# A change to a kernel

A Trainium2 kernel in raw Bass. Each change is traced through the code before it is run; then its result is given, and at the end why.

## The inputs

The reference program's inputs, by name, type and shape:

~~~text
L0_attn_x: float32 [4, 512, 128]
L0_attn_ln_g: float32 [128]
L0_attn_ln_b: float32 [128]
L0_attn_mh_g: float32 [8, 64]
L0_attn_mh_b: float32 [8, 64]
L0_attn_W_up_l: float32 [256, 128]
L0_attn_b_up_l: float32 [256]
L0_attn_W_up_r: float32 [512, 128]
L0_attn_b_up_r: float32 [512]
L0_attn_W_down: float32 [128, 512]
L0_attn_b_down: float32 [128]
L0_attn_conv_w: float32 [4]
L0_attn_conv_b: float32 []
L0_attn_W_skip: float32 [512, 256]
L0_attn_b_skip: float32 [512]
L0_attn_W_i: float32 [8, 256]
L0_attn_b_i: float32 [8]
L0_attn_W_f: float32 [8, 256]
L0_attn_b_f: float32 [8]
L0_attn_W_o: float32 [512, 256]
L0_attn_b_o: float32 [512]
L0_attn_W_q: float32 [512, 256]
L0_attn_b_q: float32 [512]
L0_attn_W_k: float32 [512, 256]
L0_attn_b_k: float32 [512]
L0_attn_W_v: float32 [512, 256]
L0_attn_b_v: float32 [512]
L0_ffn_w_router: float32 [128, 8]
L0_ffn_w1: float32 [8, 128, 512]
L0_ffn_b1: float32 [8, 512]
L0_ffn_w2: float32 [8, 512, 128]
L0_ffn_b2: float32 [8, 128]
~~~

## The kernel

This version passes the check below. Parts that the changes do not touch are left out, as marked.

~~~python
import math
from contextlib import ExitStack
import concourse.bass as bass
from concourse import mybir
F32 = mybir.dt.float32
F32R = mybir.dt.float32r
BF16 = mybir.dt.bfloat16
I32 = mybir.dt.int32
U32 = mybir.dt.uint32
ALU = mybir.AluOpType
ACT = mybir.ActivationFunctionType
AX_X = mybir.AxisListType.X
P = 128
D = 128
# ... lines 15 to 17 left out
S = NC * P
NE = 8
F = 512
# ... lines 21 to 23 left out
SLOT = D + 1
SHARE = SLOT + D
SLOT1 = SHARE + 1
RING = 4
H = 8
HD = 64
HID = H * HD
NP_ = H // 2
EARLY = NT - 4
AHEAD = 5
AMID = 6
REGION = NT
# ... lines 36 to 41 stand in the diff
for _n, _w in (("ident", 128), ("tri", 128), ("ones", 128), ("fill", 23), ("token", 16), ("rev", 8), ("thr", 16),
               ("blk", 24), ("reset16", 128), ("mask", 512), ("sel", 1024), ("decl", 128), ("decr", 4), ("reset", 512)):
    CONST[_n] = (_at, _w)
    _at += _w
# ... lines 46 to 54 left out
class Steps:
    def __init__(self, eng, sem):
        self.eng, self.sem, self.base, self.n = eng, sem, 0, 0
    def did(self, ins):
        ins.then_inc(self.sem, 1)
        self.n += 1
    def do(self, ins):
        self.did(ins)
        self.eng.wait_ge(self.sem, self.base + self.n)
    def settle(self):
        self.eng.wait_ge(self.sem, self.base + self.n)
    def loop(self, i, per):
        self.before = self.base + self.n
# ... lines 68 to 71 left out
def macaron(nc, x, consts, colpack, rowpack, w_router, w1, w2, b2, wul, wult, wurt, wqt, wkt, wskt, wvt, wot,
# ... lines 73 to 77 left out
    by_token = nc.dram_tensor("by_token", [NT * P + NBLK * P, D], F32, kind="Internal").ap()
    with ExitStack() as ctx:
        def sb(name, shape, dt=F32):
            return ctx.enter_context(nc.sbuf_tensor(name, shape, dt))
        def sem(name):
            return ctx.enter_context(nc.semaphore(name))
        bank = [ctx.enter_context(nc.psum_tensor(f"bank{i}", [P, 512], F32)) for i in range(8)]
        with ExitStack() as first:
            def whole(name, shape):
                return first.enter_context(nc.sbuf_tensor(name, shape, F32))
            W2 = whole("W2", [P, NE, FC, D])
# ... lines 89 to 95 left out
        with ExitStack() as second:
            second.enter_context(nc.sbuf_tensor("BEFORE_XN1", [P, NE * FC * D + 4 * HID], F32))
# ... lines 98 to 105 left out
        X = sb("X", [P, NT, D])
# ... lines 107 to 119 left out
        WDT = sb("WDT", [P, FC, D])
# ... lines 121 to 135 left out
        def col(name, i=0, lo=0, hi=P):
            return COLS[lo:hi, COL[name] + i:COL[name] + i + 1]
# ... lines 138 to 142 left out
        LNA = sb("LNA", [P, 8, NT])
# ... lines 144 to 165 left out
        HT = sb("HT", [P, 2, FC, P])
        YB = sb("YB", [P, RING, D])
        QKT = sb("QKT", [P, 8, 512])
        QT, KT = QKT[:, 0:4, :], QKT[:, 4:8, :]
# ... lines 170 to 176 stand in the diff
        TH = XNT[:, 2:4, :]
        TIF = sb("TIF", [P, 2, P])
        F15 = sb("F15", [P, P])
        FL = sb("FL", [P, 2, P])
# ... lines 181 to 188 left out
        GM = sb("GM", [P, 2, NC * NP_])
# ... lines 190 to 192 left out
        CMASK, ROWM, PICK = sb("CMASK", [P, NC]), sb("ROWM", [P, NC * NP_]), sb("PICK", [P, NC, H])
# ... lines 194 to 196 left out
        DEC = sb("DEC", [P, NC, NP_])
        MINB = sb("MINB", [P, NC, NP_])
        E1 = sb("E1", [P, NP_, P])
        QS = sb("QS", [P, NP_, P])
        KW = sb("KW", [P, 2, H, HD])
        VX = sb("VX", [P, 2, H, HD + 1])
        RTH = sb("RTH", [P, HID])
        xn_flat = XN0[:, :, :].rearrange("p t w -> p (t w)")
        OT = xn_flat[:, 0:2 * HID].rearrange("p (i n) -> p i n", i=2)
# ... lines 206 to 209 left out
        def x_at(f, t):
            return XN1[:, t, SLOT:SHARE] if f == 1 and t >= NT - 2 else X[:, t, :]
# ... lines 212 to 215 left out
        H2 = w1r_flat[:, 0:HID].rearrange("p (h d) -> p h d", h=H)
        SQ = w1r_flat[:, HID:2 * HID].rearrange("p (h d) -> p h d", h=H)
        CS = sb("CS", [P, NP_, HD + 1])
        DN = sb("DN", [P, 2, 2, NP_])
        HS = sb("HS", [P, 4, H])
# ... lines 221 to 223 left out
        CREDIT = sb("CREDIT", [1, 13])
        x_loaded = [sem(f"x_loaded_{q}") for q in range(4)]
        first_loaded, consts_loaded, cols_loaded = sem("first_loaded"), sem("consts_loaded"), sem("cols_loaded")
        ffn_loaded, folds_loaded, attn_loaded = sem("ffn_loaded"), sem("folds_loaded"), sem("attn_loaded")
        router_sum, router_ready = sem("router_sum"), sem("router_ready")
        cleared, constants_cast = sem("cleared"), sem("constants_cast")
        counted, picks_ready, ones_made = sem("counted"), sem("picks_ready"), sem("ones_made")
        bif_scaled, bif_full, carry_ready = sem("bif_scaled"), sem("bif_full"), sem("carry_ready")
        fill_made = sem("fill_made")
        slots_filled = [sem(f"slots_filled_{f}") for f in range(2)]
        dve_step, pool_step = sem("dve_step"), sem("pool_step")
        def per_ffn(name):
            return [sem(f"{name}_{f}") for f in range(2)]
        def per_ffn_ring(name, n=RING):
            return [[sem(f"{name}_{f}_{i}") for i in range(n)] for f in range(2)]
# ... lines 239 to 243 left out
        scattered_early, roots_ready = sem("scattered_early"), sem("roots_ready")
        x_copied, share_ready = [sem(f"x_copied_{i}") for i in range(2)], sem("share_ready")
        experts_ready = sem("experts_ready")
# ... lines 247 to 251 left out
        y_loaded, ffn_done = [sem(f"y_loaded_{q}") for q in range(4)], sem("ffn_done")
        folds_ready, fold_full, folds_split = sem("folds_ready"), sem("fold_full"), sem("folds_split")
        skip_bias_ready = sem("skip_bias_ready")
        attn_consts = sem("attn_consts")
# ... lines 256 to 261 stand in the diff
        rth_ready, m3_ready = sem("rth_ready"), sem("m3_ready")
        dm_full, dm_free, st_full, pt_ready = sem("dm_full"), sem("dm_free"), sem("st_full"), sem("pt_ready")
# ... lines 264 to 269 stand in the diff
        NB_ = bank[6:8]
        EARLY_LOGITS, EARLY_RANKS = PJ[1], PJ[0]
        LATE_LOGITS, LATE_RANKS = bank[6], bank[7]
        PJ_USES = ["z", "x0", "x1", "v0", "o0", "gates", "r0", "q0", "q1", "q2", "q3", "k0", "k1", "k2", "k3", "s0",
# ... lines 274 to 276 left out
        def pj_uses(b):
            return LAST_USES if isinstance(b, int) and b == NB - 1 else PJ_USES
        TR_USES = ["k0", "k1", "u0", "k2", "u1", "o0", "d0", "u2", "o1", "d1", "o2", "d2", "o3", "d3"]
# ... lines 280 to 284 left out
        def pj_read_at(b, use):
            return pj_free[pj_bank(use)], b * (NPJ // 2) + pj_uses(b).index(use) // 2 + 2
# ... lines 287 to 294 left out
        def tr_read_at(b, use):
            return tr_free, tr_at(b, use) + 1
# ... lines 297 to 311 left out
        GROUPS = [[(0, NT // 2), (NT // 2, NT)], [(0, NT - 4), (NT - 4, NT)]]
        TAIL = NBLK // RING * RING
        @block.sync
        def _(sp):
            for q in range(4):
                sp.dma_start(X[:, 4 * q:4 * q + 4, :], x_v[:, 4 * q:4 * q + 4, :]).then_inc(x_loaded[q], 16)
# ... lines 318 to 330 left out
            for f in range(2):
                if f == 1:
# ... lines 333 to 338 left out
                    sp.wait_ge(*tr_read_at(NB - 2, "d3"))
                    sp.dma_start(XN1[:, 0:EARLY, SLOT:SHARE], X[:, 0:EARLY, :]).then_inc(x_copied[0], 16)
                    sp.dma_start(W2[:, :, :, :], w2).then_inc(w2_loaded, 16)
                    sp.wait_ge(*tr_read_at(NB - 1, "d1"))
                    sp.dma_start(XN1[:, EARLY:NT - 2, SLOT:SHARE], X[:, EARLY:NT - 2, :]).then_inc(x_copied[1], 16)
# ... lines 344 to 347 left out
                def load_block(k, j, row):
                    sp.dma_start(XBS[f][:, j, :], slots[f][bass.ds(row, P), :]).then_inc(xb_loaded[f][j], 16)
# ... lines 350 to 362 left out
                first = [row_of(j) for j in range(RING)]
# ... lines 364 to 379 left out
        def _(pool):
            g = nc.gpsimd
            step = Steps(pool, pool_step)
# ... lines 383 to 398 left out
            def rstd(f, group):
                lo, hi = GROUPS[f][group]
                pool.wait_ge(var_ready[f], group + 1)
                g.tensor_tensor(LNA[:, 5, lo:hi], LNA[:, 4, lo:hi], MHALF[:, lo:hi], ALU.pow).then_inc(rstd_ready[f], 1)
# ... lines 403 to 408 left out
            def ffn(f):
                if f == 0:
                    pool.wait_ge(first_loaded, 32)
                    g.tensor_copy(FILL[:, :, D], const("fill")).then_inc(fill_made, 1)
# ... lines 413 to 421 left out
                else:
# ... lines 423 to 425 left out
                    pool.wait_ge(*tr_read_at(NB - 1, "d3"))
# ... lines 427 to 438 left out
            def norms(b):
                pool.wait_ge(a_var, 2 * b + 1)
                g.tensor_tensor(LA[:, 7, :], LA[:, 5, :], MHALF[:, 0:4], ALU.pow).then_inc(a_rstd, 1)
                pool.wait_ge(a_var, 2 * b + 2)
                g.tensor_tensor(LA[:, 6, :], LA[:, 4, :], MHALF[:, 0:4], ALU.pow).then_inc(a_rstd, 1)
            def roots(b, c):
                pool.wait_ge(hvar_ready, b * NC + c + 1)
                g.tensor_tensor(HS[:, 3, :], HS[:, 2, :], MHALF[:, 0:H], ALU.pow).then_inc(roots_ready, 1)
# ... lines 447 to 477 left out
        def _(act):
# ... lines 479 to 481 left out
            def xn_channels(f, q):
# ... lines 483 to 491 left out
                a.activation(XNT[:, q, :], bank[q % 2][:, :], ACT.Copy).then_inc(done, 1)
            def layer_norm(f, group):
                act.wait_ge(shift_ready[f], group + 1)
                for t in range(*GROUPS[f][group]):
# ... lines 496 to 499 left out
                    a.activation(XN[f][:, t, 0:D], x_at(f, t), ACT.Identity, scale=LNA[:, 5, t:t + 1],
                                 bias=LNA[:, 6, t:t + 1]).then_inc(xn_ready[f], 1)
            def exponentials(f, lo, hi):
                act.wait_ge(shifted[f], 2 if lo else 1)
                a.activation(EX[:, lo:hi, :], EX[:, lo:hi, :], ACT.Exp).then_inc(exp_ready[f], 1)
# ... lines 505 to 507 left out
            def copy_w1(k, e):
# ... lines 509 to 513 left out
                a.activation(B2R[:, k % RING, :], B2[:, e, :], ACT.Copy)
                a.activation(W1R[:, k % 2, :], W1[:, e, :], ACT.Copy).then_inc(w1_copied[1], 1)
            experts = []
            def ffn(f):
# ... lines 518 to 525 left out
                if f == 0:
# ... lines 527 to 531 left out
                    a.activation(IDB[:, :], ident, ACT.Copy)
                    a.activation(TRIB[:, :], const("tri"), ACT.Copy)
                    a.activation(ONESB[:, :], const("ones"), ACT.Copy)
                    a.activation(MASKB[:, :], const("mask"), ACT.Copy)
                    act.wait_ge(picks_ready, 1)
                    a.activation(SELQ[:, :, :].rearrange("p c (h s) -> p (c h) s", h=H),
                                 PICK[:, :, :].rearrange("p c h -> p (c h)").unsqueeze(2).to_broadcast([P, NC * H, P]),
                                 ACT.Copy).then_inc(constants_cast, 1)
                    act.wait_ge(fold_full, 2)
                    a.activation(WCH[:, :], bank[5][:, 0:256], ACT.Copy).then_inc(w_high, 1)
                    act.wait_ge(fold_full, 4)
                    act.wait_ge(skip_bias_ready, 1)
                    for high, i in ((WURH, 6), (WVH, 7), (WOH, 4)):
                        a.activation(high[:, :], bank[i][:, :], ACT.Copy).then_inc(w_high, 1)
                def x_block(k, j):
                    act.wait_ge(xbt_full[f], k + 1)
                    a.activation(XBT[:, j % 2, :], bank[j % 2][:, 0:P], ACT.Copy).then_inc(xbt_copied[f], 1)
                def relu(k, j):
                    act.wait_ge(h_full[f], 2 * k + 1)
                    for c in range(2 + f):
                        ins = a.activation(HT[:, j % 2, c, :], bank[2 + j % 2][:, c * P:(c + 1) * P], ACT.Relu,
                                           bias=W1R[:, j % 2, F + c:F + c + 1])
                    ins.then_inc(relu_act[f], 1)
                def turn(k, j, n):
                    if not (isinstance(k, int) and k + 2 >= NBLK):
                        x_block(k + 2, (j + 2) % RING)
                    if not (isinstance(k, int) and k + 1 >= NBLK):
                        relu(k + 1, (j + 1) % RING)
                    if f == 1 and isinstance(k, int) and k + 3 < AHEAD:
                        copy_w1(k + 3, experts[k + 3])
                x_block(0, 0)
                x_block(1, 1)
                relu(0, 0)
# ... lines 565 to 570 stand in the diff
            def head_silu(b):
                act.wait_ge(xc_ready, b + 1)
                for j in range(2):
                    act.wait_ge(*pj_full_at(b, f"x{j}"))
                    i = pj_bank(f"x{j}")
                    a.activation(YH[:, j, :], PJ[i][:, :], ACT.Identity, scale=0.5, bias=HBX[:, j:j + 1])\
                     .then_inc(pj_free[i], 1)
                act.wait_ge(*pj_read_at(b, "x0"))
                act.wait_ge(*pj_read_at(b, "x1"))
                a.activation(TH, YH, ACT.Tanh).then_inc(tanh_ready, 1)
            def round_xc(b):
                act.wait_ge(xc_ready, b + 2)
                a.activation(XCH[:, :, :], XC[:, :, :], ACT.Copy).then_inc(xc_high, 1)
            def head_gates(b):
                act.wait_ge(*pj_full_at(b, "gates"))
                i = pj_bank("gates")
                a.activation(TIF[:, 1, :], PJ[i][:, P:2 * P], ACT.Tanh, scale=1.0 / CAP, bias=BIF[:, 1:2])
                a.activation(TIF[:, 0, :], PJ[i][:, 0:P], ACT.Tanh, scale=1.0 / CAP, bias=BIF[:, 0:1])\
                 .then_inc(pj_free[i], 1)
            def head_qk(b, m):
# ... lines 591 to 593 left out
                a.activation(QKT[:, m, :], PJ[i][:, :], ACT.Identity, bias=col("bq", m)).then_inc(pj_free[i], 1)
            def head_columns(b):
                act.wait_ge(*dm_full_at(b, "columns"))
                cols = DM[:, 0:2 * P].rearrange("p (i c r) -> p i c r", i=2, c=NC)
                per_chunk = DM[:, 2 * P:2 * P + 2 * NC * NP_].rearrange("p (i c m) -> p i c m", i=2, c=NC)
                a.activation(AC[:, :, :], cols[:, 0, :, 0:H], ACT.Copy)
                a.activation(EW[:, :, :], cols[:, 1, :, 0:H], ACT.Exp)
                a.activation(MINB[:, :, :], per_chunk[:, 1], ACT.Copy)
                a.activation(DEC[:, :, :], per_chunk[:, 0], ACT.Exp).then_inc(dm_free, 1)
                act.wait_ge(*dm_read_at(b, "columns"))
            def take(b, c, what):
                act.wait_ge(*pj_full_at(b, f"{what}{c}"))
                i = pj_bank(f"{what}{c}")
                if what == "v":
                    a.activation(VX[:, c % 2, :, 0:HD], PJ[i][:, :].rearrange("p (h d) -> p h d", h=H), ACT.Copy)\
                        .then_inc(pj_free[i], 1)
                elif what == "o":
                    a.activation(OT[:, c % 2, :], PJ[i][:, :], ACT.Tanh, scale=0.5).then_inc(pj_free[i], 1)
                elif what == "r":
                    a.activation(RTH[:, :], PJ[i][:, :], ACT.Tanh, scale=0.5).then_inc(rth_ready, 1)
                else:
                    a.activation(SK[c], PJ[i][:, :], ACT.Copy).then_inc(pj_free[i], 1)
            def decays(b, c, hf):
                n = b * NC + c
                act.wait_ge(pt_ready, 2 * n + 1)
                act.wait_ge(*dm_full_at(b, f"{('even', 'odd')[hf]}{c}"))
                for m in range(4):
                    h = 2 * m + hf
                    ins = a.activation(DT[:, hf, m, :], DM[:, m * P:(m + 1) * P], ACT.Exp, bias=AC[:, c, h:h + 1])
                ins.then_inc(dm_free, 1)
            def state_decays(b, c):
                n = b * NC + c
                act.wait_ge(qs_ready, n + 1)
                act.wait_ge(*dm_full_at(b, f"state{c}"))
# ... lines 628 to 633 stand in the diff
            def out_t(b, c):
                act.wait_ge(*tr_full_at(b, f"o{c}"))
                a.activation(OUTT[:, :, :].rearrange("p m t -> p (m t)"), TR[:, :], ACT.Copy, scale=0.5)\
                    .then_inc(tr_free, 1)
            def chunk(b, c, last):
# ... lines 639 to 657 left out
                    head_gates(b + 1)
                if nxt:
                    take(*nxt, "r")
                if c < NC - 1:
# ... lines 662 to 670 stand in the diff
            def sequence(b, last):
                for c in range(NC):
                    chunk(b, c, last)
                if not last:
# ... lines 675 to 690 left out
            def split_weights():
# ... lines 692 to 694 left out
                for high, weights, scale in ((WQH, WQT, 1.0), (WKH, WKT, HD ** -0.5), (WSKH, WSKT, 1.0)):
                    a.activation(high[:, :, :], weights[:, :, :], ACT.Copy, scale=scale).then_inc(w_high, 1)
# ... lines 697 to 715 left out
        def _(pe):
# ... lines 717 to 723 left out
            def xn_channels(f, q):
                if f == 0:
                    pe.wait_ge(x_loaded[q], 16)
                else:
                    pe.wait_ge(*tr_read_at(q, "d3"))
                if f == 1 and q == 3:
                    pe.wait_ge(*pj_read_at(NB - 1, "lg"))
# ... lines 731 to 739 left out
            def logits(f, q):
# ... lines 741 to 744 left out
                else:
                    dst = LATE_LOGITS
                    pe.wait_ge(xt_copied[f], 1)
                    pe.wait_ge(hv_read, NB * NC + 1)
# ... lines 749 to 753 left out
            def early_logits(q):
                pe.wait_ge(*pj_read_at(NB - 1, f"xt{q}"))
# ... lines 756 to 783 left out
            def ffn(f):
# ... lines 785 to 799 left out
                else:
# ... lines 801 to 815 left out
                    for i, w, bias in ((7, WVT, "bv"), (4, WOT, "bo")):
                        for j in range(2):
                            mm(bank[i][:, :], FOLD[:, j, :], w[:, j, :], j == 0, False)
                        mm(bank[i][:, :], ident[0:1, :], row(bias, HID)[0:1, :], False, True).then_inc(fold_full, 1)
# ... lines 820 to 831 left out
                def turn_x(k, j, n):
                    pe.wait_ge(xb_loaded[f][j], 16 * (n + 1))
                    t_.transpose(bank[j % 2][:, 0:P], XBS[f][:, j, 0:D], ident).then_inc(xbt_full[f], 1)
                def up(k, j):
                    pe.wait_ge(xbt_copied[f], k + 1)
                    pe.wait_ge(w1_copied[f], k + 1)
                    first = 2 + f
# ... lines 839 to 869 left out
            def tr_wait(b, use):
                pe.wait_ge(tr_free, tr_at(b, use))
                return TR
            def head_z(b):
                dst = pj_wait(b, "z")
                first = isinstance(b, int) and b == 0
                if first:
                    pe.wait_ge(first_z_ready, 1)
                else:
                    pe.wait_ge(z_ready, b + 1)
                for j in range(4):
                    if first and j == 2:
                        pe.wait_ge(z_ready, 1)
                    ins = t_.transpose(dst[:, j * P:(j + 1) * P], ZB[:, j, :], ident)
                ins.then_inc(pj_full, 1)
            def head_x(b):
                pe.wait_ge(xt_high, b + 1)
                for j in range(2):
# ... lines 888 to 891 left out
                    if j == 0:
                        pe.wait_ge(*pj_read_at(b, "z"))
# ... lines 894 to 928 left out
            def head_columns(b):
                pe.wait_ge(rows_ready, b + 1)
                dst = dm_wait(b, "columns")
                for i in range(2):
                    t_.transpose(dst[:, i * P:(i + 1) * P], AG[:, i, :], ident)
                mm(dst[:, 2 * P:2 * P + 2 * NC * NP_], DECLQ[:, :], GM[:, :, :].rearrange("p i n -> p (i n)"))\
# ... lines 935 to 940 stand in the diff
            def project(b, c, what):
                at = slice(c * P, (c + 1) * P)
                if what == "s":
                    parts = [((XCH[:, j, at], XCL[:, j, at]), (WSKH[:, j, :], WSKL[:, j, :])) for j in range(2)]
# ... lines 945 to 953 left out
            def decays(b, c, hf):
                dm_wait(b, f"{('even', 'odd')[hf]}{c}")
                mm(DM[:, :], IDB[:, :], MASKB[:, :], True, False)
                for m in range(4):
                    h = 2 * m + hf
                    ins = mm(DM[:, m * P:(m + 1) * P], SELQ[:, c, h * P:(h + 1) * P], M3[:, :], False, m == 3)
                ins.then_inc(dm_full, 1)
            def state_decays(b, c):
                dm_wait(b, f"state{c}")
                for m in range(4):
                    ins = mm(DM[:, m * P:(m + 1) * P], SELQ[:, c, 2 * m * P + HD:2 * m * P + HD + P], M3[:, :])
                ins.then_inc(dm_full, 1)
            def scores(b, c):
                if c == 0:
                    pe.wait_ge(*pj_read_at(b, "k2"))
                    pe.wait_ge(*pj_read_at(b, "k3"))
                for m in range(4):
                    for hf in range(2):
                        rows = slice(hf * HD, (hf + 1) * HD)
                        ins = mm(SB[hf][:, m * P:(m + 1) * P], KT[rows, m, c * P:(c + 1) * P],
                                 QT[rows, m, c * P:(c + 1) * P])
                        if m == 3:
                            ins.then_inc(st_full, 1)
            def from_state(b, c):
                n = b * NC + c
# ... lines 979 to 984 stand in the diff
                first = HD if c == 0 else 0
                for m in range(4):
                    for hf in range(2):
                        rows = slice(hf * HD, (hf + 1) * HD)
                        for half in [slice(0, P)] if m == 0 else [slice(0, HD), slice(HD, P)]:
                            mm(NB_[hf][half, m * 65 + first:(m + 1) * 65], QS[rows, m, half], CS[rows, m, first:],
                               m == 0, False)
            def to_state(b, c):
                pe.wait_ge(*pj_read_at(b, f"v{c}"))
                assert TR_USES.index(f"u{c}") > TR_USES.index(f"k{c}")
                dst = tr_wait(b, f"u{c}")
                for h in range(H):
                    rows = slice((h % 2) * HD, (h % 2 + 1) * HD)
                    ins = mm(dst[rows, (h // 2) * 65:(h // 2 + 1) * 65], KW[:, c % 2, h, :], VX[:, c % 2, h, :])
                ins.then_inc(tr_full, 1)
            def values(b, c):
                pe.wait_ge(*pj_read_at(b, f"v{c}"))
                for hf in range(2):
                    pe.wait_ge(pt_ready, 2 * (b * NC + c) + hf + 2)
                    for m in range(4):
                        for half in (slice(0, HD), slice(HD, P)):
                            ins = mm(NB_[hf][half, m * 65:(m + 1) * 65], PT[:, hf, m, half], VX[:, c % 2, 2 * m + hf, :],
# ... lines 1007 to 1014 left out
            def down_out(b, c):
                dst = tr_wait(b, f"d{c}")
                for m in range(4):
                    ins = mm(dst[:, 0:D], OUTT[:, m, :], WDT[:, m, :], m == 0, m == 3)
# ... lines 1019 to 1127 left out
        def _(dve):
            v = nc.vector
            step = Steps(dve, dve_step)
            do, did = step.do, step.did
            def bc(ap, shape):
                return ap.unsqueeze(len(ap.shape)).to_broadcast(shape)
# ... lines 1134 to 1142 left out
            def combine(q):
                dve.wait_ge(y_loaded[q], 16)
                for t in range(4 * q, 4 * q + 4):
                    v.scalar_tensor_tensor(out=X[:, t, :], in0=YG[:, t, :], scalar=RT[:, 3, t:t + 1],
                                           in1=X[:, t, :], op0=ALU.mult, op1=ALU.add).then_inc(ffn_done, 1)
                dve.wait_ge(ffn_done, 4 * q + 4)
            def layer_moments(f, group):
                lo, hi = GROUPS[f][group]
# ... lines 1151 to 1156 left out
                v.tensor_scalar(LNA[:, 4, lo:hi], LNA[:, 3, lo:hi], 1e-5, None, ALU.add).then_inc(var_ready[f], 1)
# ... lines 1158 to 1161 left out
            def shift(f, group):
                lo, hi = GROUPS[f][group]
# ... lines 1164 to 1181 left out
            def shares(f, lo, hi):
                dve.wait_ge(exp_ready[f], 2 if lo else 1)
# ... lines 1184 to 1187 left out
                else:
                    dve.wait_ge(*pj_full_at(NB - 1, "s3"))
                    v.tensor_scalar(XN1[:, lo:hi, SHARE], RT[:, 3, lo:hi], 0.5, None, ALU.mult).then_inc(share_ready, 1)
# ... lines 1191 to 1204 left out
            def early_choice():
# ... lines 1206 to 1209 left out
                dve.wait_ge(*pj_read_at(NB - 1, "lg"))
# ... lines 1211 to 1333 left out
            def blocks(f):
# ... lines 1335 to 1347 left out
                def relu(k, j):
                    dve.wait_ge(h_full[f], 2 * k + 2)
                    first = 2 + f
# ... lines 1351 to 1434 left out
            def attn_setup():
# ... lines 1436 to 1446 left out
                v.memset(CREDIT[:, 10:11], 0.0).then_inc(folds_ready, 1)
                dve.wait_ge(fold_full, 1)
                do(v.tensor_copy(FOLD[:, :, :].rearrange("p j c -> p (j c)"), bank[4][:, 0:2 * D]))
# ... lines 1450 to 1456 left out
                did(v.tensor_scalar(COLS[:, COL["bk"]:COL["bk"] + 4], COLS[:, COL["bk"]:COL["bk"] + 4],
                                    HD ** -0.5, None, ALU.mult))
# ... lines 1459 to 1467 left out
                do(v.tensor_tensor(SK23[0:1, 0, :], SK23[0:1, 0, :], SKIPB[0:1, :].bitcast(F32), ALU.subtract))
                do(v.tensor_copy(SKIPB[64:65, :], SK23[0:1, 0, :]))
                v.memset(CREDIT[:, 11:12], 0.0).then_inc(skip_bias_ready, 1)
                for i, s in enumerate((*pj_free, tr_free, xc_ready, pt_ready, dm_free, hv_read,
                                       outg_ready, hn_ready, qs_ready)):
                    v.memset(CREDIT[:, i:i + 1], 0.0).then_inc(s, 1)
# ... lines 1474 to 1482 left out
                did(v.tensor_tensor(WCL[:, :], bank[5][:, 0:256], WCH[:, :].bitcast(F32), ALU.subtract))
                for n, (low, high, i) in enumerate(((WURL, WURH, 6), (WVL, WVH, 7), (WOL, WOH, 4))):
                    dve.wait_ge(w_high, n + 2)
                    did(v.tensor_tensor(low[:, :], bank[i][:, :], high[:, :].bitcast(F32), ALU.subtract))
                step.settle()
                v.memset(CREDIT[:, 12:13], 0.0).then_inc(folds_split, 1)
            def norm_moments(b):
                for j in range(4):
                    did(v.bn_stats(SA[:, j, :], X[:, bass.ds(b * 4 + j, 1), :].rearrange("p a d -> p (a d)")))
                step.settle()
# ... lines 1493 to 1512 stand in the diff
            def low_weights():
                dve.wait_ge(w_high, 5)
                did(v.tensor_tensor(WQL[:, :, :], WQT[:, :, :], WQH[:, :, :].bitcast(F32), ALU.subtract))
                dve.wait_ge(w_high, 6)
                did(v.scalar_tensor_tensor(out=WKL[:, :, :], in0=WKT[:, :, :], scalar=HD ** -0.5,
                                           in1=WKH[:, :, :].bitcast(F32), op0=ALU.mult, op1=ALU.subtract))
                dve.wait_ge(w_high, 7)
                did(v.tensor_tensor(WSKL[:, :, :], WSKT[:, :, :], WSKH[:, :, :].bitcast(F32), ALU.subtract))
                step.settle()
                v.memset(CREDIT[:, 0:1], 0.0).then_inc(w_low, 1)
            def low_xt(b):
                dve.wait_ge(xt_high, b + 1)
                v.tensor_tensor(XTL[:, :], PJ[0][:, :], XTH[:, :].bitcast(F32), ALU.subtract).then_inc(pj_free[0], 1)
            def low_xc(b):
                dve.wait_ge(xc_high, b + 1)
                dve.wait_ge(*pj_full_at(b, "gates"))
                v.tensor_tensor(XCL[:, :, :], XC[:, :, :], XCH[:, :, :].bitcast(F32), ALU.subtract).then_inc(xc_low, 1)
            def silu(b):
                dve.wait_ge(tanh_ready, b + 1)
# ... lines 1532 to 1538 stand in the diff
                do(v.tensor_scalar(F15[:, :], TIF[:, 1, :], CAP, None, ALU.mult))
                do(v.tensor_tensor_scan(FL[:, 0, :], const("ones"), F15[:, :], 0.0, ALU.mult, ALU.add))
                do(v.scalar_tensor_tensor(out=AG[:, 0, :], in0=TIF[:, 0, :], scalar=CAP, in1=FL[:, 0, :],
                                          op0=ALU.mult, op1=ALU.subtract))
                do(v.tensor_tensor_scan(FL[:, 1, :], AG[:, 0, :], AG[:, 0, :], NEG, ALU.max, ALU.max))
                v.tensor_tensor(ENDS[:, :, :], bc(FL[:, :, P - 1], [P, 2, NC]),
                                CMASK[:, :].unsqueeze(1).to_broadcast([P, 2, NC]), ALU.mult).then_inc(carry_ready, 1)
            def gate_rows(b):
# ... lines 1547 to 1554 left out
                did(v.tensor_scalar(AG[:, 1, :], AG[:, 0, :], MM[:, P - 1:P], None, ALU.subtract))
                did(v.tensor_tensor(PAIR[:, 0:1], PAIR[:, 1:2], MM[:, P - 1:P], ALU.subtract))
                step.settle()
                v.tensor_tensor(GM[:, :, :], bc(PAIR[:, :], [P, 2, NC * NP_]),
                                ROWM[:, :].unsqueeze(1).to_broadcast([P, 2, NC * NP_]), ALU.mult).then_inc(rows_ready, 1)
# ... lines 1560 to 1566 left out
            def take_k(b, c):
# ... lines 1568 to 1570 left out
                v.tensor_tensor(KW[:, c % 2, :, :], TR[:, :].rearrange("p (h d) -> p h d", h=H),
                                bc(EW[:, c, :], [P, H, HD]), ALU.mult).then_inc(tr_free, 1)
# ... lines 1573 to 1577 left out
            def weigh(b, c, hf):
                n = b * NC + c
                dve.wait_ge(st_full, 2 * n + hf + 1)
                dve.wait_ge(*dm_read_at(b, f"{('even', 'odd')[hf]}{c}"))
                v.tensor_tensor(PT[:, hf, :, :].rearrange("p m t -> p (m t)"), SB[hf][:, :],
                                DT[:, hf, :, :].rearrange("p m t -> p (m t)"), ALU.mult).then_inc(pt_ready, 1)
            def scale_q(b, c):
                n = b * NC + c
                dve.wait_ge(*dm_read_at(b, f"state{c}"))
                v.tensor_tensor(QS[:, :, :], QT[:, :, c * P:(c + 1) * P], E1[:, :, :], ALU.mult).then_inc(qs_ready, 1)
            def new_state(b, c):
# ... lines 1589 to 1594 stand in the diff
                dve.wait_ge(*tr_read_at(b, f"u{c}"))
            def centre(b, c):
# ... lines 1597 to 1616 stand in the diff
                 .then_inc(cen_ready, 1)
# ... lines 1618 to 1624 stand in the diff
                do(v.tensor_tensor(H2[:, :, :], H2[:, :, :], bc(HS[:, 3, :], [P, H, HD]), ALU.mult))
                do(v.tensor_tensor(flat, flat, row("mhg", HID), ALU.mult))
                dve.wait_ge(*pj_read_at(b, f"s{c}"))
                v.tensor_tensor(flat, flat, SK[c], ALU.add).then_inc(hn_ready, 1)
            def last_addend(b):
                dve.wait_ge(*pj_read_at(b, "r3"))
                dve.wait_ge(*pj_read_at(b, "s3"))
                did(v.tensor_tensor(SK[3], SK[3], GR[3], ALU.mult))
            def last_gate_scale():
                step.settle()
                did(v.tensor_tensor(GR[3], GR[3], row("mhg", HID), ALU.mult))
            def last_scale():
                flat = H2[:, :, :].rearrange("p h d -> p (h d)")
                step.settle()
                did(v.tensor_tensor(flat, flat, GR[3], ALU.mult))
            def last_products(b):
                flat = H2[:, :, :].rearrange("p h d -> p (h d)")
                step.settle()
                dve.wait_ge(roots_ready, NC * b + 4)
                do(v.tensor_tensor(H2[:, :, :], H2[:, :, :], bc(HS[:, 3, :], [P, H, HD]), ALU.mult))
                dve.wait_ge(*tr_full_at(b, "o2"))
                v.tensor_tensor(OUT[:, :], flat, SK[3], ALU.add).then_inc(outg_ready, 1)
            def gate(b, c):
                dve.wait_ge(hn_ready, b * NC + c + 2)
                dve.wait_ge(*pj_read_at(b, f"r{c}"))
                if c:
                    dve.wait_ge(*tr_full_at(b, f"o{c - 1}"))
                v.tensor_tensor(OUT[:, :], H2[:, :, :].rearrange("p h d -> p (h d)"), GR[c], ALU.mult)\
                 .then_inc(outg_ready, 1)
            def update_x(b, c):
                dve.wait_ge(*tr_full_at(b, f"d{c}"))
                t = X[:, bass.ds(b * 4 + c, 1), :].rearrange("p a d -> p (a d)")
                to = t
                if isinstance(b, int) and b == NB - 1 and c >= 2:
                    dve.wait_ge(*pj_full_at(b, "s3"))
                    to = x_at(1, 4 * b + c)
                v.tensor_tensor(to, t, TR[:, 0:D], ALU.add).then_inc(tr_free, 1)
            def chunk(b, c, last):
# ... lines 1663 to 1694 left out
                if last and c == 2:
                    shift(1, 0)
# ... lines 1697 to 1736 left out
            ffn(0)
            take_r(0, 0)
            gate_scans(0)
            add_u(0)
# ... lines 1741 to 1747 stand in the diff
            step.looped(NB - 1)
            sequence(NB - 1, True)
            dve.wait_ge(*tr_read_at(NB - 1, "d3"))
            ffn(1)
def _shape_constants(np):
# ... lines 1753 to 1763 left out
    put("decl", (np.arange(H)[:, None] % 2) == (np.arange(P)[None, :] >= HD))
    put("decr", (np.arange(H)[:, None] // 2) == np.arange(NP_)[None, :])
# ... lines 1766 to 1773 left out
def kernel(**inputs):
# ... lines 1775 to 1796 left out
    arrays = {
        "x": a["x"].reshape(NT * P, D), "consts": _shape_constants(np), "colpack": cols, "rowpack": rows,
# ... lines 1799 to 1813 left out
~~~

## The check

Each version is built for the chip and then run in the instruction-level simulator with its race detector on. The run must end, and the outputs must be finite and agree with the reference within bounds. A version can fail by a data race, a semaphore race, a deadlock, NaN or inf, wrong values, a read of memory that it has not written, or a refusal by the build. The simulator fills memory that was never written with NaN and refuses most reads of bytes that still belong to an earlier tile. The race detector takes semaphore waits and drains, with what follows from them, as order. Queue order serves between TensorE's matmuls and transposes, except in the row-tile case below; on another engine it does not order a compute instruction's write after an earlier compute instruction's read, whatever the distance. It also counts as data races, when nothing orders them, two engines on one PSUM bank and 32-partition quadrant, reads included; two matmuls from different row tiles of one tiling mode into one bank and quadrant; and two Pool instructions in which different Q7 cores both read or both write the same 16 partitions, the cores being counted from each operand's start partition. A wait on an engine's compute instruction covers its earlier compute instructions. Most reads of SBUF or PSUM bytes last written under another tensor's name are refused, padding included.

## Change 1, to the kernel above

~~~diff
--- before.py
+++ after.py
@@ -36,6 +36,7 @@
 NSLOT = NE * REGION + NBLK - AHEAD
 FROWS = 4
 CAP = 15.0
+HEAD_EPS = 1.0e-6
 NEG = -1.0e30
 CONST = {}
 _at = 0
@@ -170,7 +171,6 @@
         FILL = QKT[:, :, :].rearrange("p a n -> p (a n)")[:, 0:NBLK * SLOT].rearrange("p (k w) -> p k w", w=SLOT)
         YG = QT.rearrange("p a (t d) -> p (a t) d", d=D)
         ZB = sb("ZB", [P, 4, D])
-        UB = sb("UB", [P, 4, D])
         SA = sb("SA", [P, 4, 6])
         LA = sb("LA", [P, 12, 4])
         YH = XNT[:, 0:2, :]
@@ -256,6 +256,7 @@
         w2_loaded, w_high, w_low = sem("w2_loaded"), sem("w_high"), sem("w_low")
         xt_high, xc_high, xc_low = sem("xt_high"), sem("xc_high"), sem("xc_low")
         a_var, a_rstd, z_ready, first_z_ready = sem("a_var"), sem("a_rstd"), sem("z_ready"), sem("first_z_ready")
+        z_shift_ready = sem("z_shift_ready")
         pj_full, pj_free = sem("pj_full"), [sem(f"pj_free_{i}") for i in range(2)]
         tr_full, tr_free = sem("tr_full"), sem("tr_free")
         tanh_ready, xc_ready, rows_ready = sem("tanh_ready"), sem("xc_ready"), sem("rows_ready")
@@ -264,6 +265,7 @@
         hv_full, hv_read, cs_ready, qs_ready = sem("hv_full"), sem("hv_read"), sem("cs_ready"), sem("qs_ready")
         cen_ready, sq_ready, hvar_ready = sem("cen_ready"), sem("sq_ready"), sem("hvar_ready")
         hn_ready, outg_ready = sem("hn_ready"), sem("outg_ready")
+        cs_copied = sem("cs_copied")
         PJ = bank[0:2]
         TR, DM = bank[2], bank[3]
         SB = bank[4:6]
@@ -565,6 +567,12 @@
                 if f == 1:
                     copy_w1(2, experts[2])
                 over_blocks(act, turn)
+            def z_scaled(b):
+                act.wait_ge(z_shift_ready, b)
+                for j in range(4):
+                    t = X[:, bass.ds(b * 4 + j, 1), 1:].rearrange("p a d -> p (a d)")
+                    ins = a.activation(ZB[:, j, 1:], t, ACT.Identity, scale=LA[:, 7, j:j + 1], bias=LA[:, 8, j:j + 1])
+                ins.then_inc(z_ready, 1)
             def head_in(b):
                 act.wait_ge(*pj_full_at(b, "z"))
                 a.activation(XTH[:, :], PJ[0][:, :], ACT.Copy).then_inc(xt_high, 1)
@@ -628,6 +636,10 @@
                 for m in range(4):
                     ins = a.activation(E1[:, m, :], DM[:, m * P:(m + 1) * P], ACT.Exp, bias=MINB[:, c, m:m + 1])
                 ins.then_inc(dm_free, 1)
+            def first_state(b):
+                act.wait_ge(*tr_read_at(b, "u0"))
+                a.activation(CS[:, :, 0:HD], TR[:, 0:260].rearrange("p (m d) -> p m d", m=4)[:, :, 0:HD], ACT.Copy)\
+                    .then_inc(cs_copied, 1)
             def squares(b, c):
                 act.wait_ge(cen_ready, b * NC + c + 1)
                 a.activation(SQ[:, :, :], H2[:, :, :], ACT.Square).then_inc(sq_ready, 1)
@@ -662,9 +674,13 @@
                     take(*nxt, "s")
                 elif last:
                     layer_norm(1, 0)
+                if c == 0:
+                    first_state(b)
                 if last and c == 2:
                     xn_channels(1, 0)
                     xn_channels(1, 1)
+                if c == 1 and not last:
+                    z_scaled(b + 1)
                 if c == 2 and not last:
                     head_in(b + 1)
                     head_silu(b + 1)
@@ -935,6 +951,8 @@
                     .then_inc(dm_full, 1)
             def k_tokens(b, c):
                 dst = tr_wait(b, f"k{c}")
+                if c == 2:
+                    pe.wait_ge(cs_copied, b + 1)
                 for m in range(4):
                     ins = t_.transpose(dst[:, m * P:(m + 1) * P], KT[:, m, c * P:(c + 1) * P], ident)
                 ins.then_inc(tr_full, 1)
@@ -979,6 +997,8 @@
                 if c == 0:
                     pe.wait_ge(cs_ready, b + 1)
                 else:
+                    if c == 1:
+                        pe.wait_ge(cs_copied, b + 1)
                     pe.wait_ge(*tr_read_at(b, f"u{c - 1}"))
                 pe.wait_ge(hv_read, n + 1)
                 pe.wait_ge(qs_ready, n + 2)
@@ -1493,20 +1513,31 @@
                 moments(SA, LA, D)
                 v.tensor_scalar(LA[:, 5, :], LA[:, 3, :], 1.0 + 1e-6, 1e-11, ALU.mult, ALU.add).then_inc(a_var, 1)
                 v.tensor_scalar(LA[:, 4, :], LA[:, 3, :], 1e-5, None, ALU.add).then_inc(a_var, 1)
-                xs = X[:, bass.ds(b * 4, 4), :]
-                do(v.tensor_tensor(UB[:, :, :], xs, bc(LA[:, 0, :], [P, 4, D]), ALU.subtract))
             def scale_norm(b):
                 dve.wait_ge(a_rstd, 2 * b + 1)
-                halves = [(0, 2, first_z_ready), (2, 4, z_ready)] if isinstance(b, int) else [(0, 4, z_ready)]
-                for lo, hi, ready in halves:
-                    v.tensor_tensor(ZB[:, lo:hi, 1:], UB[:, lo:hi, 1:], bc(LA[:, 7, lo:hi], [P, hi - lo, D - 1]),
-                                    ALU.mult).then_inc(ready, 1)
+                first = isinstance(b, int)
+                shift = v.scalar_tensor_tensor(out=LA[:, 8, :], in0=LA[:, 0, :], scalar=-1.0, in1=LA[:, 7, :],
+                                               op0=ALU.mult, op1=ALU.mult)
+                if not first:
+                    shift.then_inc(z_shift_ready, 1)
+                    return
+                do(shift)
+                for j in range(4):
+                    did(v.tensor_scalar(ZB[:, j, 1:], X[:, j, 1:], LA[:, 7, j:j + 1], LA[:, 8, j:j + 1],
+                                        ALU.mult, ALU.add))
+                    if j % 2:
+                        step.settle()
+                        v.memset(CREDIT[:, j // 2:j // 2 + 1], 0.0).then_inc((first_z_ready, z_ready)[j // 2], 1)
             def add_u(b):
                 dve.wait_ge(a_rstd, 2 * b + 2)
+                did(v.scalar_tensor_tensor(out=LA[:, 9, :], in0=LA[:, 0, :], scalar=-1.0, in1=LA[:, 6, :],
+                                           op0=ALU.mult, op1=ALU.mult))
+                did(v.tensor_scalar(LA[:, 10, :], LA[:, 6, :], 1.0, None, ALU.add))
+                step.settle()
+                dve.wait_ge(z_ready, b + 1)
                 for j in range(4):
                     t = X[:, bass.ds(b * 4 + j, 1), :].rearrange("p a d -> p (a d)")
-                    did(v.scalar_tensor_tensor(out=t, in0=UB[:, j, :], scalar=LA[:, 6, j:j + 1], in1=t,
-                                               op0=ALU.mult, op1=ALU.add))
+                    did(v.tensor_scalar(t, t, LA[:, 10, j:j + 1], LA[:, 9, j:j + 1], ALU.mult, ALU.add))
                 step.settle()
                 xs = X[:, bass.ds(b * 4, 4), :]
                 do(v.tensor_tensor(xs, xs, row("bdown", D).unsqueeze(1).to_broadcast([P, 4, D]), ALU.add))
@@ -1532,7 +1563,6 @@
                 v.scalar_tensor_tensor(out=XC[:, :, :], in0=TH, scalar=1.0, in1=YH,
                                        op0=ALU.add, op1=ALU.mult).then_inc(xc_ready, 1)
             def reset_state():
-                did(v.memset(CS[:, :, 0:HD], 0.0))
                 v.memset(CS[:, :, HD:HD + 1], 1.0).then_inc(cs_ready, 1)
             def gate_scans(b):
                 dve.wait_ge(*pj_read_at(b, "gates"))
@@ -1589,6 +1619,13 @@
                 dve.wait_ge(*tr_full_at(b, f"u{c}"))
                 if c == 0:
                     dve.wait_ge(cs_ready, b + 1)
+                    v.tensor_tensor(CS[:, :, HD], DEC[:, 0, :],
+                                    TR[:, 0:260].rearrange("p (m d) -> p m d", m=4)[:, :, HD],
+                                    ALU.add).then_inc(tr_free, 1)
+                    return
+                if c == 1:
+                    dve.wait_ge(*tr_read_at(b, "u0"))
+                    dve.wait_ge(cs_copied, b + 1)
                 do(v.tensor_tensor(CS[:, :, :], CS[:, :, :], bc(DEC[:, c, :], [P, NP_, HD + 1]), ALU.mult))
                 v.tensor_tensor(CS[:, :, :], CS[:, :, :], TR[:, 0:260].rearrange("p (m d) -> p m d", m=4),
                                 ALU.add).then_inc(tr_free, 1)
@@ -1597,20 +1634,21 @@
                 n = b * NC + c
                 sums = [NB_[hf][:, 0:260].rearrange("p (m d) -> p m d", m=4) for hf in range(2)]
                 h2 = H2[:, :, :].rearrange("p (m two) d -> p two m d", two=2)
+                opened = OT[:, c % 2, :].rearrange("p (m two d) -> p two m d", two=2, d=HD)
                 for hf in range(2):
                     dve.wait_ge(hv_full, 2 * n + hf + 1)
-                    did(v.tensor_scalar(DN[:, 0, hf, :], sums[hf][:, :, HD], 1.0, 2.0, ALU.max, ALU.mult))
-                step.settle()
-                do(v.reciprocal(DN[:, 1, :, :], DN[:, 0, :, :]))
-                did(v.tensor_tensor(h2[:, 0], sums[0][:, :, 0:HD], bc(DN[:, 1, 0, :], [P, NP_, HD]), ALU.mult))
-                step.settle()
-                v.tensor_tensor(h2[:, 1], sums[1][:, :, 0:HD], bc(DN[:, 1, 1, :], [P, NP_, HD]), ALU.mult)\
-                 .then_inc(hv_read, 1)
+                    did(v.tensor_scalar(DN[:, 0, hf, :], sums[hf][:, :, HD], 1.0, 2.0 * HEAD_EPS ** 0.5,
+                                        ALU.max, ALU.mult))
+                    if hf == 0:
+                        dve.wait_ge(*pj_read_at(b, f"o{c}"))
+                    ins = v.scalar_tensor_tensor(out=h2[:, hf], in0=opened[:, hf], scalar=1.0,
+                                                 in1=sums[hf][:, :, 0:HD], op0=ALU.add, op1=ALU.mult)
+                    if hf == 0:
+                        did(ins)
+                        step.settle()
+                ins.then_inc(hv_read, 1)
+                did(v.tensor_tensor(DN[:, 1, :, :], DN[:, 0, :, :], DN[:, 0, :, :], ALU.mult))
                 dve.wait_ge(hv_read, n + 2)
-                dve.wait_ge(*pj_read_at(b, f"o{c}"))
-                flat = H2[:, :, :].rearrange("p h d -> p (h d)")
-                do(v.scalar_tensor_tensor(out=flat, in0=OT[:, c % 2, :], scalar=1.0, in1=flat,
-                                          op0=ALU.add, op1=ALU.mult))
                 do(v.tensor_reduce(HS[:, 0, :], H2[:, :, :], AX_X, ALU.add))
                 do(v.tensor_scalar(HS[:, 0, :], HS[:, 0, :], 1.0 / HD, None, ALU.mult))
                 v.tensor_tensor(H2[:, :, :], H2[:, :, :], bc(HS[:, 0, :], [P, H, HD]), ALU.subtract)\
@@ -1618,7 +1656,9 @@
             def variance(b, c):
                 dve.wait_ge(sq_ready, b * NC + c + 1)
                 do(v.tensor_reduce(HS[:, 1, :], SQ[:, :, :], AX_X, ALU.add))
-                v.tensor_scalar(HS[:, 2, :], HS[:, 1, :], 1.0 / HD, 1e-6, ALU.mult, ALU.add).then_inc(hvar_ready, 1)
+                sums, var = (HS[:, i, :].rearrange("p (m two) -> p two m", two=2) for i in (1, 2))
+                v.scalar_tensor_tensor(out=var, in0=sums, scalar=1.0 / HD, in1=DN[:, 1, :, :],
+                                       op0=ALU.mult, op1=ALU.add).then_inc(hvar_ready, 1)
             def norm_products(b, c):
                 dve.wait_ge(roots_ready, NC * b + c + 1)
                 flat = H2[:, :, :].rearrange("p h d -> p (h d)")
@@ -1741,7 +1781,7 @@
             gate_rows(0)
             gate_copies(0)
             weigh(0, 0, 0)
-            PER = 74
+            PER = 69
             with dve.Fori(0, NB - 1) as b:
                 step.loop(b, PER)
                 sequence(b, False)
~~~

### Trace

1. The hunks in order.
 - `HEAD_EPS` constant added.
 - `UB` tile removed (4·128·4 = 2048 bytes per partition freed).
 - Semaphores `z_shift_ready` and `cs_copied` added.
 - ACT `z_scaled(b)`: reads X columns 1 on, LA 7 and 8; writes ZB; increments `z_ready`.
 - ACT `first_state(b)`: copies TR into CS[..0:HD]; increments `cs_copied`.
 - ACT `chunk`: calls `first_state` at c == 0 and `z_scaled(b+1)` at c == 1.
 - PE `k_tokens` c == 2 and `from_state` c == 1 wait on `cs_copied`.
 - DVE `scale_norm`, `add_u`: use LA rows 8, 9, 10 in place of UB.
 - DVE `reset_state`: the memset of CS[..0:HD] goes.
 - DVE `new_state`: c == 0 only updates column HD.
 - DVE `centre`, `variance`: reordered, epsilon scaled by DN squared.
 - `PER` goes from 74 to 69.

2. Space and names. UB leaves and no tile arrives. LA is `[P, 12, 4]`, so rows 8 to 10 exist. Does `moments(SA, LA, D)` use rows 8 to 10? Its body is left out; the printed lines use rows 0, 3, 4, 5, 6 and 7. Two more semaphores must fit; the total is not printed. Nothing here fails on printed lines.

3. Normalisation algebra. Old: u = x − mean, z = u·LA7. New: x·LA7 − mean·LA7, which is equal. Old add_u: x + (x − mean)·LA6. New: x·(1 + LA6) − mean·LA6, equal, followed by the `bdown` addition. LA9 and LA10 are each `did`, then `settle`, before their use as scalar operands.

4. scale_norm for b = 0. `do(shift)` waits for LA8. Four `did` products follow; at j = 1 `settle` and a memset raises `first_z_ready`; at j = 3 the memset raises `z_ready` to 1. The CREDIT columns 0 and 1 are rewritten; earlier memsets on them are the same engine's, and `attn_setup` ended with a `CREDIT[:, 12:13]` memset after settling. Would a write after a write on DVE be a race? The check names a write after an earlier read as unordered; `low_weights` already rewrites `CREDIT[:, 0:1]` the same way, and the later `settle` waits on a later DVE step, which covers earlier DVE instructions. Closed by `step.settle()` before each memset.

5. z_scaled for b + 1 ≥ 1. ACT at `z_scaled(b)` waits `z_shift_ready ≥ b`. Increments come for every non-int b: is each later call non-int? In the loop b runs 0..NB−2, and the call for the next block is b + 1, an expression, so the first such call raises it to 1 and ACT waits for 1. Block NB−1 is prepared inside the last loop trip. Matches. X was written by `combine`; DVE's shift depends on stats of X read after those writes, and the wait on DVE's shift covers earlier instructions. LA7 is written by Pool through `a_rstd`, which DVE waited on at `2 * b + 1` before the shift, so ACT gains that order too.

6. ZB overwrite. ACT writes ZB for b+1 at c == 1 of block b. PE last read ZB in `head_z(b)`, whose product ACT consumed in `head_in(b)` by `pj_full` "z" earlier on the same queue. PE's `head_z(b+1)` waits `z_ready ≥ b + 2` by its `b + 1` form. Counts: b = 0 gives 1, each z_scaled adds 1. Column 0 of ZB is untouched as before. Are DVE reads of ZB elsewhere present? None are printed.

7. add_u writes X in place while ACT reads X. It now has `dve.wait_ge(z_ready, b + 1)` before the writes. For b+1 that is b+2, after z_scaled's increment, whose four activations precede it on ACT. LA8 and LA7 are next written by the following block, after this wait. Could DVE reach add_u before ACT reaches z_scaled, forming a cycle? ACT's z_scaled sits at the end of chunk 1, before `head_in(b+1)` in chunk 2. ACT reaches it after its chunk 1 work, which needs DVE's `centre(b,0)` at most for squares. The DVE chunk order is left out, so where `add_u(b+1)` stands is unseen.

8. State, c == 0. TR use "u0" is filled by PE and DVE's `tr_full_at` wait precedes the column HD add. CS[..HD] is 1 from `reset_state`; old: 1·DEC0 + TR; new: DEC0 + TR. Equal. DVE increments `tr_free`. ACT's `first_state` waits `tr_read_at(b,"u0")`, thus after the DVE read of bank 2, so ACT and DVE do not collide on it. It copies the other columns, equal to old 0·DEC + TR.

9. Who protects bank 2 after DVE's early `tr_free`? TR_USES: k0, k1, u0, k2, u1. The use after u0 is k2, and PE's `k_tokens(b,2)` waits `cs_copied ≥ b + 1` after `tr_wait`. first_state runs once per block, so the count is b + 1. Closed. Is the DVE `take_k(2)` read ordered after ACT's? It follows PE's transpose, through `tr_full`.

10. Overwrite of CS by `first_state(b)`. The last readers of CS in block b−1 are PE's `from_state(b−1,3)` matmuls. ACT's first_state waits on DVE's u0 read of block b, which followed `cs_ready`; the DVE memset of column HD in `reset_state` already had to be ordered after those reads by a wait earlier on DVE, `hv_full` in `centre(b−1,3)`, which follows values after from_state. `reset_state`'s call place is not printed, but DVE wrote the same tile there before. DVE's last write of the CS columns 0:HD, `new_state(b−1,2)`, is earlier than the waited DVE instruction. In c == 0, `from_state` reads only column HD because `first = HD`, so no unwritten bytes are read.

11. Column race at c == 0. DVE's write of CS[..HD] in `new_state(b,0)` against PE's `from_state(b,0)` read of that column: the printed body shows no `hv_full` wait, but old code wrote the whole CS, column HD included, after the same unseen ordering. ACT writes only 0:HD, which PE does not read at c == 0. At c == 1 PE waits `cs_copied` and `tr_read_at u0`. DVE at c == 1 waits both before CS is rescaled. Later chunks inherit them.

12. Deadlock at c == 0. ACT calls first_state near the end of chunk 0, after `take(*nxt, "s")`. PE needs it at `k_tokens(b,2)` and `from_state(b,1)`. Does ACT, before first_state, wait on something PE issues after k_tokens(b,2)? Chunk 0 on ACT takes things of the next chunk, "v1", "o1", "r1", "s1", and the u-list order puts k2 after u0 and before u1. PE's unit order is left out. `o0` by `out_t` follows u1 and would sit in a later chunk. No cycle is visible.

13. centre. Old: h2 = sums/(2·max(den,1)), times (1+OT). New: g = sums·(1+OT); scaling by s = 1/(2·max) gives variance var_g·s² + 1e-6; multiplying by 1/s²: var_g + 4·max²·1e-6. DN0 = max·2·sqrt(1e-6) = 2e-3·max, its square is 4e-6·max². Exact. Head order: DN is [2, hf, m]; h = 2m + hf; the `"p (m two) -> p two m"` views agree.

14. Orders in centre. DN0 writes for hf 0 and g for hf 0 settle; for hf 1 the DN `did` is not settled at once. DN1 = DN0·DN0 is issued after `ins.then_inc(hv_read, 1)` with no wait on hf 1's DN0 write. Is a same-engine read after write unordered here? The Trainium skill's VectorE page says the DRAIN does not make a same-engine read-after-write safe without a semaphore, though one intervening DVE op removes the staleness it measured.

15. Test it against the code. The sequence for hf = 1 is `did(DN0[1])`, the scalar_tensor_tensor writing h2[:,1] with hv_read, then `did(tensor_tensor DN1 = DN0·DN0)`. Between them no `settle`; `dve.wait_ge(hv_read, n + 2)` comes after the product. The `hf == 0` settle precedes the hf 1 write. So no semaphore orders DN0[1]'s write before its read. The check's wording names semaphore waits and drains as order; on an engine other than TensorE it says queue order does not order a write after an earlier read, whatever the distance, and the contrast implies that a read after a write may be served by distance. One full [P,4,64] instruction stands in between, which is the one intervening op.

16. Does the old code show any such distance? `last_addend` and the old centre settle before each dependent read, but the old `did(CS memset)` also left none. In `attn_setup` and `low_weights` settle precedes dependents. The printed text cannot show a tolerated distance-two read; but "whatever the distance" applies to write after read only, which leaves distance two tolerable for write then read.

17. Other reads. `variance` reads DN1 after `sq_ready`, which follows `cen_ready` from a later DVE instruction and covers it. The next `centre` writes DN0 after later settles. OT read now precedes `hv_read`; PE writes the next sums only after it. h2 against PJ "o": ACT must take o before; `pj_read_at` is now waited earlier, with ACT's `take("o")` not depending on hv_read in print.

18. PER. Removed per block: UB `do` 1, reset memset 1, new_state c == 0 `do` 1, centre. Old centre dids: 2 + 1 + 1 + 1 + 2 = 7; new: 2 + 1 + 1 + 2 = 6; four chunks give −4. add_u gains 2. scale_norm symbolic: 0. Sum −1 −1 −1 −4 +2 = −5, and 74 − 5 = 69. Matches.

19. Weighing. Counts, algebra and PSUM hand-offs close. The riskiest access is the DN0 read of step 15, with one instruction between it and its write; its only cover is that intervening op. Should the detector not take it, the first failure would be a data race. The forecast leans to a pass, by a modest margin.

Verdict before the run: it passes the check (chance of passing: 58 in 100).

### Result

The version failed with a data race.

~~~text
RaceCondition: Single-core race (core 0)
READ(DN) without proper synchronization with prior op WRITE(DN) which is DVE instruction #354, but this READ is only synchronized with DVE instructions through #353.
Prior Instruction I-5161 : DVE TensorScalarPtr wait:S[hv_full]>=R[DVE_tmp_5071] out=[dt.float32@DN_set+4:[[16, 128], [1, 4]]] in=[dt.float32@bank7_set+64:[[512, 128], [65, 4]], 1, 0.002] op0=AluOpType.max reverse0=False op1=AluOpType.mult reverse1=False apply_transpose=False is_tensor_scalar_addr=False is_scalar_tensor_tensor=False is_tensor_tensor_scan=False negate_second_output=False  update:S[dve_step]++1
Current Instruction I-5163 : DVE TensorTensor out=[dt.float32@DN_set+8:[[16, 128], [1, 8]]] in=[dt.float32@DN_set:[[16, 128], [1, 8]], dt.float32@DN_set:[[16, 128], [1, 8]]] op=AluOpType.mult  update:S[dve_step]++1
~~~

## Trying a fix

Step 15 found it: #354 (I-5161) is the `hf` 1 write at DN+4, I-5163 the product; #353 is as far as the waits reach. A repair needs a wait after that write. `do` there also orders the `hf` 0 write of `h2`, which lost its settle.

~~~diff
--- before.py
+++ after.py
@@ -1638,5 +1638,5 @@
                 for hf in range(2):
                     dve.wait_ge(hv_full, 2 * n + hf + 1)
-                    did(v.tensor_scalar(DN[:, 0, hf, :], sums[hf][:, :, HD], 1.0, 2.0 * HEAD_EPS ** 0.5,
+                    do(v.tensor_scalar(DN[:, 0, hf, :], sums[hf][:, :, HD], 1.0, 2.0 * HEAD_EPS ** 0.5,
                                         ALU.max, ALU.mult))
                     if hf == 0:
~~~

`do` increments `dve_step` once, as `did` does, so `PER` stays 69, and its wait covers both halves of DN before the product and every earlier DVE access to H2 before each write of it. The wait is on DVE's own instruction, so it adds no cycle. The remaining risk is a fault hidden so far, chiefly in the new ACT hand-offs `z_scaled` and `first_state`, whose neighbouring lines are partly left out. A pass is likely. Chance of passing: 77 in 100.

The patched version passed the check.

The run confirms that a wait after each `DN` write cures the race and that `PER` of 69 still holds; the patched version was not run on a chip. The reported pair needs only the wait after the `hf` 1 write, since the settle that ends the `hf` 0 pass already covers the `hf` 0 write of `DN`. The order for the `hf` 0 write of `h2` after earlier accesses was not tested alone, and the lines of `chunk` that bear on it are left out, so its need is unproven.

## Why change 1 failed

By the check and its message, a same-engine VectorE read after a write needs a semaphore wait or a drain that covers the write. Before the change, `step.settle()` ahead of `v.reciprocal` gave it. The Trainium skill's VectorE page reports that one intervening DVE operation removed the staleness it measured; one stood here, so by that measurement a chip may have read correct values, which no run here shows.

The trace in hindsight. Step 14 found the exact pair and asked the right question. Step 15 then dismissed it: "the contrast implies that a read after a write may be served by distance", and step 16 concluded that this "leaves distance two tolerable for write then read". That was inferred from the phrase "whatever the distance". The check lists what the detector takes as order: semaphore waits and drains, with queue order for TensorE. An intervening VectorE instruction is not on that list. The page's measurement concerns staleness on silicon, not the detector.

Step 16 compared the case with the old `did(CS memset)`. That shows no tolerated distance: the memset behind it writes the disjoint `CS[:, :, HD:HD + 1]`, and `new_state` read the tile only after a wait on `cs_ready`, which that later memset raises and which therefore covers the earlier one. The printed evidence pointed the other way, since the old `centre` settled between its `DN` writes and their reader. Step 16 is also wrong that `last_addend` settles before a dependent read: its printed body has two `pj_read_at` waits and no `settle`.

Step 19 accordingly leaned to a pass, though step 15 had stated that no semaphore orders the write before its read. The instruction count in step 18 holds, and the patched version passed with it unchanged.

To carry over. When a rewrite of a VectorE sequence drops a `settle`, check that every later read of a tile still follows a wait or a drain covering the last write of the bytes read, including the write of the final loop trip, and that every later write still follows one covering the earlier accesses, reads and writes, to its bytes; one intervening VectorE instruction does not satisfy this race detector.
